# A change to a kernel

A Trainium2 kernel in raw Bass. Each change is traced through the code before it is run; then its result is given, and at the end why.

## The kernel

This version passes the check below. Parts that the changes do not touch are left out, as marked.

~~~python
from contextlib import ExitStack
import numpy as np
import concourse.bass as bass
from concourse import mybir
F32 = mybir.dt.float32
BF16 = mybir.dt.bfloat16
I32 = mybir.dt.int32
U32 = mybir.dt.uint32
ALU = mybir.AluOpType
ACT = mybir.ActivationFunctionType
AX = mybir.AxisListType
P = 128
N = 6250
E = 106250
F = 256
H = 8
# ... lines 17 to 21 left out
GT = P // H
NG = -(-E // (P * GT))
T = NG * GT
EP = T * P
ROW = F + 2 * H
L = 2 * T
NFIX = -(-T // P)
# ... lines 29 to 33 left out
CH = 2 * P
# ... lines 35 to 39 left out
def clear_semaphores(nc, sems):
# ... lines 41 to 46 left out
def build(nc, x, src_t, dst_t, dst_g, first_row, last_row, edge_b, W1, as1, ad1, We1, ae1, b1, W2, as2, ad2, We2,
          ae2, b2, Wqkv, bqkv, Wout, bout, rw1, rb1, rw2, rb2, ew1, eb1, ew2, eb2, ew3, eb3, out):
    with ExitStack() as top:
        def sb(name, shape, dt=F32, ctx=top):
            return ctx.enter_context(nc.sbuf_tensor(name, shape, dt))
        def pb(name, shape, ctx):
            return ctx.enter_context(nc.psum_tensor(name, shape, F32))
        def sem(name, ctx):
# ... lines 55 to 60 stand in the diff
        same = sb("same", [P, NG, P + 1], BF16)
        ends = sb("ends", [P, NG, 2, 2])
        begins = sb("begins", [P, L + 1], BF16)
        ends_sep = sb("ends_sep", [P, L + 1], BF16)
        ends_same = sb("ends_same", [P, L + 1], BF16)
        parts = sb("parts", [P, T, 2, 2])
        src_sb = sb("src_sb", [P, T + GT], I32)
        rel = sb("rel", [P, T])
# ... lines 69 to 74 stand in the diff
        wedge = sb("wedge", [P, 2, H, H])
        gbias = sb("gbias", [P, 2, 2])
        wq = sb("wq", [P, 2, F])
        bq = sb("bq", [P, F])
        vw = sb("vw", [P, 2, F])
# ... lines 80 to 82 left out
        prepare(nc, sb, pb, sem, locals())
        blocks(nc, sb, pb, sem, locals())
        for layer in range(2):
            edges(nc, sb, pb, sem, locals())
            join(nc, sb, pb, sem, locals())
        node = nc.dram_tensor("node", (NP, MW), F32).ap()
        mid = nc.dram_tensor("mid", (NP, MW), F32).ap()
# ... lines 90 to 95 left out
        front(nc, sb, pb, sem, locals())
        dispatch(nc, sb, pb, sem, locals())
        experts(nc, sb, pb, sem, locals())
def prepare(nc, sb, pb, sem, v):
    ident, sep, same = v["ident"], v["sep"], v["same"]
    begins, ends_sep, ends_same, fix_rows = v["begins"], v["ends_sep"], v["ends_same"], v["fix_rows"]
    src_sb, rel, islast, first_sb = v["src_sb"], v["rel"], v["islast"], v["first_sb"]
    row_iota, hsel = v["row_iota"], v["hsel"]
    wext, wedge, gbias = v["wext"], v["wedge"], v["gbias"]
    wq, bq, vw, bvw, cst = v["wq"], v["bq"], v["vw"], v["bvw"], v["cst"]
    with ExitStack() as ctx:
        def tmp(name, shape, dt=F32):
            return sb(name, shape, dt, ctx)
        dst_sb = tmp("dst_sb", [P, T], I32)
        first_b = tmp("first_b", [P, T], I32)
        last_b = tmp("last_b", [P, T], I32)
        dg = tmp("dg", [P, NG, P], I32)
        pcol = tmp("pcol", [P, 1], I32)
# ... lines 114 to 123 left out
        means = tmp("means", [P, 4])
        wv = tmp("wv", [P, 2, F])
        wvT = tmp("wvT", [P, 2, F])
        wo = tmp("wo", [P, 2, F])
        bv = tmp("bv", [P, 2])
# ... lines 129 to 134 stand in the diff
        s_in = sem("prep_in", ctx)
        s_iota = sem("prep_iota", ctx)
        s_same = sem("prep_same", ctx)
        s_sep = sem("prep_sep", ctx)
        s_ready = sem("prep_ready", ctx)
# ... lines 140 to 146 stand in the diff
            loads.append((to, of))
        load(dst_sb[:], v["dst_t"])
        load(src_sb[:, 0:T], v["src_t"])
        load(first_b[:], v["first_row"].broadcast_to((P, T)))
        load(last_b[:], v["last_row"].broadcast_to((P, T)))
        load(first_sb[:], v["first_row"])
        for b in range(NFIX):
            n = min(P, T - b * P)
            load(fix_rows[0:n, b:b + 1], v["first_row"][:, b * P:b * P + n].rearrange("a p -> p a"))
        for k in range(GT):
            load(dg[H * k:H * k + H], v["dst_g"][:, k, :].unsqueeze(0).broadcast_to((H, NG, P)))
        for l in range(2):
            W, a_s, a_d, W_e, a_e = ((v[f"{n}{l + 1}"]) for n in ("W", "as", "ad", "We", "ae"))
            load(wext[:, :, l, 0:F], W.rearrange("(a p) f -> p a f", p=P))
            for j, a in enumerate((a_s, a_d, a_e)):
                load(att[:, 3 * l + j, :], a.rearrange("(a h) c -> a (h c)", a=1).broadcast_to((P, F)))
# ... lines 163 to 168 left out
        load(bq[:], bqkv[:, 0:F].broadcast_to((P, F)))
        load(wv[:], Wqkv[:, 2 * F:3 * F].rearrange("(a p) f -> p a f", p=P))
        load(wo[:], v["Wout"].rearrange("(a p) f -> p a f", p=P))
        load(bo[:], v["bout"].rearrange("(a f) -> a f", a=1).broadcast_to((P, F)))
        for a in range(2):
            load(bv[:, a:a + 1], v["bqkv"].rearrange("(a p b) -> a p b", p=P, b=1)[4 + a])
        @block.sync
        def _(sp):
            for to, of in loads[0::2]:
                sp.dma_start(to, of).then_inc(s_in, 16)
        @block.scalar
# ... lines 180 to 185 stand in the diff
            nc.gpsimd.iota(irow[:], pattern=[[1, P]], base=0, channel_multiplier=0).then_inc(s_iota, 1)
            nc.gpsimd.iota(ihead[:].rearrange("p a (h c) -> p a h c", c=C), pattern=[[4, 2], [1, 4], [0, C]],
                           base=0, channel_multiplier=0).then_inc(s_iota, 1)
            nc.gpsimd.memset(cst[:, 0:1], -0.5)
            nc.gpsimd.memset(cst[:, 1:2], 0.5)
            nc.gpsimd.memset(cst[:, 2:4], 0.0)
            nc.gpsimd.memset(ones[:], 1.0).then_inc(s_iota, 1)
            pool.wait_ge(s_same, 1)
            nc.gpsimd.tensor_scalar(sep[:], same[:], BIG, -BIG, ALU.mult, ALU.add).then_inc(s_sep, 1)
        @block.vector
        def _(vec):
            vec.wait_ge(s_iota, 4)
            nc.vector.tensor_single_scalar(bits[:, 0:1], pcol[:], 3, ALU.logical_shift_right)
# ... lines 199 to 204 stand in the diff
            nc.vector.tensor_copy(bitsf[:, 0:3], bits[:])
            vec.drain()
            nc.vector.tensor_scalar(ident[:], row_iota[:], bitsf[:, 3:4], None, ALU.is_equal)
            nc.vector.tensor_scalar(bmask[:], row_iota[:, 0:H], bitsf[:, 2:3], None, ALU.is_equal)
            nc.vector.tensor_scalar(hsel[:], headf[:], bitsf[:, 1:2], None, ALU.is_equal)
            vec.wait_ge(s_in, 16 * len(loads))
            nc.vector.tensor_tensor(rel[:], dst_sb[:], first_b[:], ALU.subtract)
            nc.vector.tensor_tensor(islast[:], dst_sb[:], last_b[:], ALU.is_equal)
            nc.vector.memset(src_sb[:, T:T + GT], 0)
# ... lines 214 to 219 left out
            nc.vector.tensor_tensor(begins[:, 2:L:2], first_b[:, 1:T], last_b[:, 0:T - 1], ALU.not_equal)
            nc.vector.tensor_tensor(same[:, :, 1:P], dg[:, :, 1:P], dg[:, :, 0:P - 1], ALU.is_equal).then_inc(s_same, 1)
# ... lines 222 to 224 left out
            for l in range(2):
                for j, to in ((0, wext[:, :, l, F:F + H]), (1, wext[:, :, l, F + H:ROW])):
                    nc.vector.tensor_tensor(prod[:], wext[:, :, l, 0:F],
                                            att[:, 3 * l + j, :].unsqueeze(1).broadcast_to((P, 2, F)), ALU.mult)
# ... lines 229 to 235 left out
                nc.vector.tensor_tensor(wedge[:, l], we_h[:, l, :].unsqueeze(1).broadcast_to((P, H, H)),
                                        bmask[:].unsqueeze(2).broadcast_to((P, H, H)), ALU.mult)
# ... lines 238 to 247 left out
            nc.vector.memset(means[:, 3:4], 0.0).then_inc(s_ready, 1)
            vec.wait_ge(s_t, 1)
            nc.vector.tensor_copy(wvT[:], tp[:].rearrange("p (b f) -> p b f", b=2)).then_inc(s_tc, 1)
            vec.wait_ge(s_mm, 1)
            nc.vector.tensor_copy(vw[:], mm0[:].rearrange("p (b f) -> p b f", b=2))
            nc.vector.tensor_tensor(bvw[:], mm1[:, 0:F], bo[:], ALU.add)
        @block.tensor
        def _(pe):
            pe.wait_ge(s_ready, 1)
            for b in range(2):
# ... lines 258 to 263 stand in the diff
                    nc.tensor.matmul(mm0[:, a * F:a * F + F], wvT[:, b, a * P:a * P + P], wo[:, b, :],
                                     start=(b == 0), stop=(b == 1))
            for b in range(2):
                last = nc.tensor.matmul(mm1[:, 0:F], bvb[:, b, :], wo[:, b, :], start=(b == 0), stop=(b == 1))
            last.then_inc(s_mm, 1)
def blocks(nc, sb, pb, sem, v):
    ident, wext, cst = v["ident"], v["wext"], v["cst"]
    vw, kvw, x = v["vw"], v["kvw"], v["x"]
    table = v["table"][0]
    with ExitStack() as ctx:
        def tmp(name, shape, dt=F32):
            return sb(name, shape, dt, ctx)
# ... lines 276 to 303 left out
        turn = pb("turn", [P, 512], ctx)
        ps_row = [pb(f"ps_row{b}", [P, 512], ctx) for b in range(2)]
        ps_k = pb("ps_k", [P, 512], ctx)
        ps_kx = [pb(f"ps_kx{a}", [P, 512], ctx) for a in range(2)]
        ps_end = pb("ps_end", [P, 512], ctx)
        names = ("w_in", "x0", "x1", "mv", "rstd", "xn", "turned", "copied", "rectified", "row", "rowc", "k", "kc", "k2", "k2r",
                 "kx", "out0", "out1", "setup", "fin", "fins", "finp", "mask")
        s = {n: sem("blk_" + n, ctx) for n in names}
        ctx.callback(clear_semaphores, nc, list(s.values()))
        block = ctx.enter_context(nc.Block())
        def run(eng, step):
            for n in range(5):
                step(n, n % 4, n // 2)
            with eng.Fori(1, NCH // 4 - 1) as i:
                for k in range(1, 5):
                    step(4 * i + k, k % 4, 2 * i + k // 2)
            for n in range(NCH - 4, NCH):
                step(n, n % 4, n // 2, more=n < NCH - 1)
        @block.sync
        def _(sp):
            sp.dma_start(wk[:], v["Wqkv"][:, F:2 * F].rearrange("(a p) f -> p a f", p=P)).then_inc(s["w_in"], 16)
            sp.dma_start(bk[:], v["bqkv"].rearrange("(a f) -> a f", a=1)[:, F:2 * F].broadcast_to((P, F))).then_inc(s["w_in"], 16)
# ... lines 326 to 328 left out
            def fetch(n, q):
                sp.wait_ge(s["xn"], n + 1)
                sp.dma_start(xb[:, q], x[bass.ds(n * CH, CH), :].rearrange("(b p) f -> p b f", p=P)).then_inc(s[f"x{q}"], 16)
# ... lines 332 to 336 left out
        def _(pool):
            nc.gpsimd.iota(inode[:], pattern=[[P, NB]], base=0, channel_multiplier=1).then_inc(s["mask"], 1)
            with pool.Fori(0, NCH) as n:
                pool.wait_ge(s["mv"], n + 1)
                nc.gpsimd.tensor_tensor(rstd[:], epsb[:], cst[:, 0:1].broadcast_to((P, 2)), ALU.pow).then_inc(s["rstd"], 1)
            pool.wait_ge(s["fin"], 1)
            nc.gpsimd.tensor_tensor(inv[:], norm[:], cst[:, 1:2].broadcast_to((P, 2)), ALU.pow).then_inc(s["finp"], 1)
        @block.vector
        def _(vec):
# ... lines 346 to 378 left out
            def centre(n):
                vec.wait_ge(s["k"], n + 1)
                nc.vector.tensor_tensor(kc[:], ps_k[:].rearrange("p (b f) -> p b f", b=2),
                                        bk[:].unsqueeze(1).broadcast_to((P, 2, F)), ALU.add).then_inc(s["kc"], 1)
            def keys(n, q):
# ... lines 384 to 388 left out
                nc.vector.tensor_tensor(inv[:], inv[:], nmask[:, bass.ds(2 * n, 2)], ALU.mult)
# ... lines 390 to 395 left out
            def step(n, u, h, more=True):
                q = u % 2
                if more:
                    moments(1 - q, h + q)
                centre(n)
                if more:
                    normalise(n + 1, (u + 1) % 4)
                keys(n, q)
            moments(0, 0)
            normalise(0, 0)
            run(vec, step)
# ... lines 407 to 428 left out
        def _(act):
            def copy(n):
# ... lines 431 to 433 left out
                nc.scalar.activation(xnT[:], turn[:].rearrange("p (a n) -> p a n", a=2), ACT.Copy).then_inc(s["copied"], 1)
# ... lines 435 to 443 left out
            def rows(n, q, h):
# ... lines 445 to 447 left out
                for b in range(2):
                    op = nc.scalar.activation(row[:, q, b, :], ps_row[b][:, 0:ROW], ACT.Copy)
                op.then_inc(s["rowc"], 1)
                act.wait_ge(s["rowc"], n + 1)
                act.dma_start(table[bass.ds(n * CH, CH), :].rearrange("(b p) f -> p b f", p=P), row[:, q]
                              ).then_inc(s[f"out{q}"], 16)
            def step(n, u, h, more=True):
                squares(n)
                if more:
                    copy(n + 1)
                rows(n, u % 2, h)
                if more:
                    rectify(n + 1)
# ... lines 461 to 463 left out
            run(act, step)
# ... lines 465 to 467 left out
        def _(pe):
            def turns(n, u):
# ... lines 470 to 472 left out
                for a in range(2):
                    for b in range(2):
                        op = nc.tensor.transpose(turn[:, a * CH + b * P:a * CH + b * P + P], xn[:, u, b, a * P:a * P + P], ident[:])
# ... lines 476 to 503 left out
            def step(n, u, h, more=True):
                key_products(n)
                if not isinstance(n, int) or n > 0:
                    sums(n - 1, (u + 3) % 4, first=isinstance(n, int) and n == 1)
                if more:
                    turns(n + 1, (u + 1) % 4)
                row_products(n)
# ... lines 511 to 514 left out
            run(pe, step)
# ... lines 516 to 518 left out
            for b in range(2):
                for a in range(2):
                    nc.tensor.transpose(ps_end[:, b * F + a * P:b * F + a * P + P], kxs[:, a, b * P:b * P + P], ident[:])
            for a in range(2):
                nc.tensor.transpose(ps_k[0:1, a * P:a * P + P], kxs[:, a, F:F + 1], ident[:])
# ... lines 524 to 533 left out
def edges(nc, sb, pb, sem, v):
    layer = v["layer"]
    ident, acc, sep, same, ends = v["ident"], v["acc"], v["sep"], v["same"], v["ends"]
    parts, src_sb, rel, islast = v["parts"], v["src_sb"], v["rel"], v["islast"]
    first_sb, row_iota, wedge = v["first_sb"], v["row_iota"], v["wedge"]
    table = v["table"][layer]
    with ExitStack() as ctx:
        def tmp(name, shape, dt=F32):
            return sb(f"e{layer}_{name}", shape, dt, ctx)
        idx = tmp("idx", [P, 2, GT], I32)
        rows = [tmp(f"rows{q}", [P, GT, ROW]) for q in range(2)]
        win = tmp("win", [P, 2, GT, H])
# ... lines 546 to 551 stand in the diff
        peak = tmp("peak", [P, P])
        seg = tmp("seg", [P, P])
        less = tmp("less", [P, P])
        tot = tmp("tot", [P, P])
        prob = tmp("prob", [P, P])
# ... lines 557 to 566 stand in the diff
        ctx.callback(clear_semaphores, nc, [*s.values(), s_on])
        block = ctx.enter_context(nc.Block())
        def plain(eng):
            eng.wait_ge(s_on, 1)
        @block.sync
        def _(sp):
            first = [sp.alloc_register(f"e{layer}_sp{k}") for k in range(GT)]
            def fetch(g, q):
                sp.wait_ge(s["scores"], g + 1)
                plain(sp)
                sp.reg_load(first, first_sb[0:1, bass.ds(g * GT, GT)])
                for k in range(GT):
# ... lines 579 to 584 stand in the diff
        @block.gpsimd
        def _(pool):
            pool.sem_inc(s_on, 1)
            def gather(g, q):
                pool.wait_ge(s["idx"], g + 1)
                for k in range(GT):
                    pool.wait_ge(s["msg"], 16 * g + k + 1)
                    pool.nop(nofuse=True)
                    nc.gpsimd.indirect_dma_start(
                        out=rows[q][:, k, :], out_offset=None, in_=table,
                        in_offset=bass.IndirectOffsetOnAxis(ap=idx[:, q, k:k + 1], axis=0)).then_inc(s[f"rows{q}"], 16)
            with pool.Fori(0, NG // 2) as i:
                for q in range(2):
# ... lines 598 to 612 stand in the diff
                vec.wait_ge(s["sum"], 16 * g + 16 + k - 3)
                nc.vector.tensor_tensor(
                    msg[:, k % 4, :].rearrange("p (h c) -> p h c", c=C),
                    rows[q][:, k, 0:F].rearrange("p (h c) -> p h c", c=C),
                    ps_pr[q][:, H * k:H * k + H].unsqueeze(2).broadcast_to((P, H, C)), ALU.mult).then_inc(s["msg"], 1)
            def indices(g, q):
                nc.vector.tensor_copy(idx[:, q, :], src_sb[:, bass.ds(g * GT, GT)]).then_inc(s["idx"], 1)
            def leaky(g, q, i, more=True):
# ... lines 621 to 623 left out
                vec.wait_ge(s["scores"], g + 3)
# ... lines 625 to 629 left out
            def highest(g):
                nc.vector.tensor_copy(sepg[:], sep[:, bass.ds(g, 1), :].rearrange("p a b -> p (a b)"))
# ... lines 632 to 635 left out
            def less_highest(g):
# ... lines 637 to 639 left out
                nc.vector.tensor_copy(ends[:, bass.ds(g, 1), :, 0:1].rearrange("p a b c -> p (a b c)"), seg[:, 0:P:P - 1])
            def running(g, q):
                vec.wait_ge(s["ex"], g + 2)
                nc.vector.tensor_tensor_scan(run[q], same[:, bass.ds(g, 1), 0:P].rearrange("p a b -> p (a b)"), ex[q],
                                             0.0, ALU.mult, ALU.add)
                vec.drain()
            def whole(g, q):
                nc.vector.tensor_tensor_scan(tot[:, ::-1], sepg[:, 1:P + 1][:, ::-1], run[q][:, ::-1], -BIG, ALU.add, ALU.max)
                vec.drain()
                nc.vector.tensor_copy(ends[:, bass.ds(g, 1), :, 1:2].rearrange("p a b c -> p (a b c)"), tot[:, 0:P:P - 1])
                nc.vector.tensor_single_scalar(run[q], tot[:], 1e-16, ALU.add)
                vec.drain()
            def inverse(q):
                nc.vector.reciprocal(seg[:], run[q])
                vec.drain()
            def probability(g, q):
                if not isinstance(g, int) or g > 0:
                    vec.wait_ge(s["probT"], g)
                nc.vector.tensor_tensor(prob[:], ex[q], seg[:], ALU.mult).then_inc(s["prob"], 1)
            def step(g, q, i, softmax=True, ahead=True):
                n, p = g + 1, 1 - q
# ... lines 661 to 669 stand in the diff
                        highest(n)
# ... lines 671 to 677 stand in the diff
                        whole(n, p)
                    if softmax and k == 12:
                        inverse(p)
# ... lines 681 to 698 stand in the diff
            running(0, 0)
            whole(0, 0)
            inverse(0)
            probability(0, 0)
            with vec.Fori(0, NG // 2 - 1) as i:
                step(2 * i, 0, i)
                step(2 * i + 1, 1, i)
            step(NG - 2, 0, NG // 2 - 1, ahead=False)
            step(NG - 1, 1, NG // 2 - 1, softmax=False, ahead=False)
# ... lines 708 to 716 stand in the diff
            def window(g, k, at):
                act.wait_ge(s["window"], 16 * g + k + 1)
                act.wait_ge(s["sum"], 16 * g + 16 + k + 1)
                plain(act)
# ... lines 721 to 757 stand in the diff
                        pe.wait_ge(s["less"], g)
                    pe.wait_ge(s[f"win{q}"], 256 * i + 256)
                    pe.wait_ge(s[f"eattr{q}"], 16 * i + 16)
                    for a in range(2):
# ... lines 762 to 774 stand in the diff
            def turn_prob(g, q):
                pe.wait_ge(s["prob"], g + 1)
                nc.tensor.transpose(ps_pr[q][:, 0:P], prob[:], ident[:]).then_inc(s["probT"], 1)
            def total(g, q, k):
                pe.wait_ge(s["msg"], 16 * g + 32 + k + 1)
                pe.wait_ge(s["taken"], 16 * g + k + 1)
                for a in range(2):
                    op = nc.tensor.matmul(ps_sum[k % 4][:, a, 0:WIN], msg[:, k % 4, a * P:a * P + P], hot[:, q, k, :],
                                          start=(a == 0), stop=True, skip_group_check=True)
                op.then_inc(s["sum"], 1)
            def step(g, q, i, softmax=True, ahead=True):
# ... lines 786 to 806 stand in the diff
            ahead_of_all(0, 4)
            turn_alpha(0)
            turn_prob(0, 0)
            ahead_of_all(1, 3)
            with pe.Fori(0, NG // 2 - 1) as i:
                step(2 * i, 0, i)
                step(2 * i + 1, 1, i)
            step(NG - 2, 0, NG // 2 - 1, ahead=False)
            step(NG - 1, 1, NG // 2 - 1, softmax=False, ahead=False)
def join(nc, sb, pb, sem, v):
    layer, acc, ends, parts = v["layer"], v["acc"], v["ends"], v["parts"]
    ident, hsel, wext, gbias, fix_rows = v["ident"], v["hsel"], v["wext"], v["gbias"], v["fix_rows"]
    begins, sep, same = v["begins"], v["ends_sep"], v["ends_same"]
    result = v["table"][1] if layer == 0 else v["conv"]
    WIDTH = ROW if layer == 0 else F
    FUNC = ACT.Relu if layer == 0 else ACT.Identity
    Q = L // 4
    with ExitStack() as ctx:
        def tmp(name, shape, dt=F32):
            return sb(f"j{layer}_{name}", shape, dt, ctx)
# ... lines 827 to 830 left out
        ex, weight = fwd, mx
        inv = tmp("inv", [H, T])
        a = tmp("a", [P, L])
        b = tmp("b", [P, L])
        total = tmp("total", [P, 2, T])
        hT = tmp("hT", [P, 2, 2, CH])
        fixT = tmp("fixT", [P, 2, T])
        row = tmp("row", [P, 2, 2, WIDTH])
        fix = tmp("fix", [P, NFIX, WIDTH])
        ps = [pb(f"j{layer}_{q}", [P, 512], ctx) for q in range(4)]
        ps_row = [[pb(f"j{layer}_row{q}{k}", [P, 512], ctx) for k in range(2)] for q in range(2)]
        names = ("pick", "picked", "less", "ex", "weight", "inv", "spread", "taken", "total", "hT", "row", "rowc",
                 "out0", "out1", "fixT", "fix", "fixc", "put", "on")
        s = {n: sem(f"j{layer}_{n}", ctx) for n in names}
# ... lines 845 to 847 left out
        def _(sp):
            def store(n, q):
                sp.wait_ge(s["rowc"], n + 3)
                sp.dma_start(result[bass.ds(n * CH, CH), :].rearrange("(b p) f -> p b f", p=P), row[:, q]
# ... lines 852 to 857 left out
        def _(pool):
            pool.wait_ge(s["out0"], 16 * (HALF + 1))
            pool.wait_ge(s["out1"], 16 * HALF)
            for f in range(NFIX):
                n = min(P, T - f * P)
                pool.wait_ge(s["fixc"], f + 1)
                nc.gpsimd.indirect_dma_start(
                    out=result, out_offset=bass.IndirectOffsetOnAxis(ap=fix_rows[0:n, f:f + 1], axis=0),
                    in_=fix[0:n, f, :], in_offset=None).then_inc(s["put"], 16)
            pool.wait_ge(s["put"], 16 * NFIX)
        @block.tensor
        def _(pe):
            def pick(what, f):
# ... lines 871 to 873 left out
                for k in range(4):
                    m = H * (4 * f + k)
                    op = nc.tensor.matmul(ps[f][0:H, 2 * NG * k:2 * NG * k + 2 * NG], ident[:, m:m + H], ends[:, :, :, what],
                                          start=True, stop=True, skip_group_check=True)
                op.then_inc(s["pick"], 1)
            def spread(of, half, f, bank):
                nc.tensor.matmul(ps[bank][:, 0:Q], hsel[0:H, half, :], of[:, f * Q:f * Q + Q], start=True, stop=True
                                 ).then_inc(s["spread"], 1)
            def project(n, q):
                pe.wait_ge(s["hT"], n + 1)
                pe.wait_ge(s["rowc"], n + 1)
                for k in range(2):
                    for h in range(2):
                        if layer == 0:
                            op = nc.tensor.matmul(ps_row[q][k][:, 0:ROW], hT[:, q, h, k * P:k * P + P], wext[:, h, 1, :],
                                                  start=(h == 0), stop=(h == 1))
                        else:
                            op = nc.tensor.transpose(ps_row[q][k][:, h * P:h * P + P], hT[:, q, h, k * P:k * P + P], ident[:])
# ... lines 892 to 917 left out
            for f in range(NFIX):
                n = min(P, T - f * P)
# ... lines 920 to 925 left out
                for h in range(2):
                    if layer == 0:
                        op = nc.tensor.matmul(ps_row[slot][k][0:n, 0:ROW], fixT[:, h, f * P:f * P + n], wext[:, h, 1, :],
                                              start=(h == 0), stop=(h == 1))
                    else:
                        op = nc.tensor.transpose(ps_row[slot][k][0:n, h * P:h * P + P], fixT[:, h, f * P:f * P + n], ident[:])
                op.then_inc(s["fix"], 1)
        @block.scalar
        def _(act):
            def entries(t):
                return t.rearrange("p (g f k e) -> p f k g e", g=NG, f=4, k=4)
            def picked(what, f):
                act.wait_ge(s["pick"], 4 * what + f + 1)
                nc.scalar.activation(entries((mx, sm)[what][:])[:, f],
                                     ps[f][0:H, 0:Q].rearrange("p (k g e) -> p k g e", k=4, e=2), ACT.Copy
                                     ).then_inc(s["picked"], 1)
            def biased(n, q):
                act.wait_ge(s["row"], n + 1)
                act.wait_ge(s["on"], 1)
                for h in range(2):
                    op = nc.scalar.activation(hT[:, q, h, :], acc[:, h, bass.ds(n * CH, CH)], FUNC,
                                              bias=gbias[:, layer, h:h + 1])
                op.then_inc(s["hT"], 1)
            def rows(n, q, i):
# ... lines 950 to 952 left out
                for k in range(2):
                    op = nc.scalar.activation(row[:, q, k, :], ps_row[q][k][:, 0:WIDTH], ACT.Copy)
# ... lines 955 to 968 left out
            nc.scalar.activation(ex[:], top[:], ACT.Exp).then_inc(s["ex"], 1)
# ... lines 970 to 972 left out
            for h in range(2):
                act.wait_ge(s["total"], h + 1)
                op = nc.scalar.activation(fixT[:, h, :], total[:, h, :], FUNC, bias=gbias[:, layer, h:h + 1])
            op.then_inc(s["fixT"], 1)
            for f in range(NFIX):
                n = min(P, T - f * P)
                slot, k = divmod(f % 4, 2)
                act.wait_ge(s["fix"], f + 1)
                nc.scalar.activation(fix[0:n, f, :], ps_row[slot][k][0:n, 0:WIDTH], ACT.Copy).then_inc(s["fixc"], 1)
        @block.vector
        def _(vec):
# ... lines 984 to 990 left out
            vec.wait_ge(s["ex"], 1)
            nc.vector.tensor_tensor(weight[:], ex[:], sm[:], ALU.mult)
# ... lines 993 to 1002 left out
            for half in range(2):
                for f in range(4):
                    vec.wait_ge(s["spread"], 4 * half + f + 1)
                    nc.vector.tensor_tensor(
                        a[:, f * Q:f * Q + Q].rearrange("p (t e) -> p t e", e=2),
                        ps[f][:, 0:Q].rearrange("p (t e) -> p t e", e=2),
# ... lines 1009 to 1018 left out
            for half in range(2):
                for f in range(2):
                    vec.wait_ge(s["spread"], 8 + 2 * half + f + 1)
                    op = nc.vector.tensor_tensor(total[:, half, f * Q:f * Q + Q], total[:, half, f * Q:f * Q + Q],
                                                 ps[2 * half + f][:, 0:Q], ALU.mult)
                op.then_inc(s["total"], 1)
def run_chunks(eng, step):
    for n in range(-2, 5):
        step(n, 0, n)
    with eng.Fori(1, NCH // 4 - 1) as i:
        for k in range(1, 5):
            step(4 * i + k, i, k)
    for n in range(NCH - 4, NCH + 2):
        step(n, 0, n)
def there(n):
    return not isinstance(n, int) or 0 <= n < NCH
def front(nc, sb, pb, sem, v):
    ident, cst, wq, bq, vw, bvw, kvw = (v[k] for k in ("ident", "cst", "wq", "bq", "vw", "bvw", "kvw"))
    logits, x, conv, node = (v[k] for k in ("logits", "x", "conv", "node"))
    ew, eb, eb3 = v["ew"], v["eb"], v["eb3b"]
    with ExitStack() as ctx:
        def tmp(name, shape, dt=F32):
            return sb("f_" + name, shape, dt, ctx)
# ... lines 1042 to 1061 left out
        ps_x, ps_q2, ps_y, ps_q, ps_m, ps_r = (pb("f_ps_" + n, [P, 512], ctx) for n in ("x", "q2", "y", "q", "m", "r"))
# ... lines 1063 to 1065 left out
        s = {n: sem("f_" + n, ctx) for n in names}
# ... lines 1067 to 1072 left out
        later += [(eb3[:], v["eb3"].rearrange("(a e) f -> a e f", a=1).broadcast_to((P, NEXP, F)))]
        small = [(rw1[:], v["rw1"].rearrange("(a p) f -> p a f", p=P)),
                 (rb1[:], v["rb1"].rearrange("(p b) -> p b", b=1)), (rw2[:], v["rw2"]),
                 (rb2[:], v["rb2"].rearrange("(a f) -> a f", a=1).broadcast_to((P, NEXP)))]
# ... lines 1077 to 1080 left out
        def _(sp):
            def step(n, i, k):
                if isinstance(n, int) and 0 <= n < 5:
                    for to, of in later[n::5]:
                        sp.dma_start(to, of).then_inc(s["w_in"], 16)
                if there(n + 2):
                    q, at = (k + 2) % 2, (n + 2) * CH
                    sp.wait_ge(s["base"], n + 3)
                    sp.dma_start(xb[:, q], x[bass.ds(at, CH), :].rearrange("(b p) f -> p b f", p=P)).then_inc(s[f"x{q}"], 16)
                    sp.dma_start(cb[:, q], conv[bass.ds(at, CH), :].rearrange("(b p) f -> p b f", p=P)).then_inc(s[f"c{q}"], 16)
                if there(n - 1):
                    sp.wait_ge(s["x2"], n)
                    sp.dma_start(node[bass.ds((n - 1) * CH, CH), 0:F].rearrange("(b p) f -> p b f", p=P), x2[:, (k - 1) % 4]
                                 ).then_inc(s[f"x2{(k - 1) % 4}"], 16)
                    sp.wait_ge(s["yn"], n)
                    sp.dma_start(node[bass.ds((n - 1) * CH, CH), F:2 * F].rearrange("(b p) f -> p b f", p=P), yn[:, (k - 1) % 2]
                                 ).then_inc(s[f"y{(k - 1) % 2}"], 16)
# ... lines 1098 to 1105 left out
        def _(pool):
            def step(n, i, k):
                m, q, u = n + 2, (k + 2) % 2, (k + 2) % 4
                if there(m):
                    pool.wait_ge(s["eps"], m + 1)
                    nc.gpsimd.tensor_tensor(rstd[:, 0], eps[:, 0], cst[:, 0:1].broadcast_to((P, 2)), ALU.pow).then_inc(s["rstd"], 1)
                if there(n + 1):
                    pool.wait_ge(s["qss"], n + 2)
                    nc.gpsimd.tensor_tensor(qs[:, 4:6], qs[:, 2:4], cst[:, 1:2].broadcast_to((P, 2)), ALU.pow).then_inc(s["qsr"], 1)
                if there(m):
                    pool.wait_ge(s["xn"], m + 1)
                    if not isinstance(m, int):
                        pool.wait_ge(s[f"x2{u}"], 16 * (i + (k + 2) // 4))
                    elif m >= 4:
                        pool.wait_ge(s[f"x2{u}"], 16 * (m // 4))
                    nc.gpsimd.tensor_tensor(x2[:, u], xb[:, q], xn[:], ALU.add)
                    pool.drain()
                    pool.wait_ge(s[f"c{q}"], 16 * (2 * i + (k + 2) // 2) + 16)
                    nc.gpsimd.tensor_tensor(x2[:, u], x2[:, u], cb[:, q], ALU.add)
                    pool.drain()
                    nc.gpsimd.tensor_tensor(x2[:, u], x2[:, u], bvw[:].unsqueeze(1).broadcast_to((P, 2, F)), ALU.add
                                            ).then_inc(s["base"], 1)
                if there(n):
                    pool.wait_ge(s["eps2"], n + 1)
                    nc.gpsimd.tensor_tensor(rstd[:, 1], eps[:, 1], cst[:, 0:1].broadcast_to((P, 2)), ALU.pow).then_inc(s["rstd2"], 1)
            run_chunks(pool, step)
        @block.vector
        def _(vec):
# ... lines 1134 to 1146 left out
            def step(n, i, k):
# ... lines 1148 to 1153 left out
                if there(n + 1):
                    vec.wait_ge(s["q"], n + 2)
                    nc.vector.tensor_tensor(qc[:], ps_q[:].rearrange("p (b f) -> p b f", b=2),
                                            bq[:].unsqueeze(1).broadcast_to((P, 2, F)), ALU.add).then_inc(s["qc"], 1)
                if there(n - 2):
                    vec.wait_ge(s["lg"], n - 1)
                    nc.vector.tensor_tensor(logits[:, bass.ds(2 * n - 4, 2), :],
                                            ps_r[:, CH:CH + 2 * NEXP].rearrange("p (b e) -> p b e", b=2),
                                            rb2[:].unsqueeze(1).broadcast_to((P, 2, NEXP)), ALU.add).then_inc(s["lgc"], 1)
# ... lines 1163 to 1200 left out
        def _(act):
            def turned(ps, to, wait, at, done):
                act.wait_ge(s[wait], at)
                nc.scalar.activation(to, ps[:].rearrange("p (a m) -> p a m", a=2), ACT.Copy).then_inc(s[done], 1)
            def step(n, i, k):
                if there(n):
                    turned(ps_q2, q2T[:], "qt", n + 1, "qtc")
                if there(n + 1):
                    act.wait_ge(s["qc"], n + 2)
                    if there(n):
                        act.wait_ge(s["qt"], n + 1)
                    for b in range(2):
                        nc.scalar.activation(q2[:, b, :], qc[:, b, :], ACT.Square, accum_out=qs[:, b:b + 1])
                    act.drain()
                    for b in range(2):
                        op = nc.scalar.activation(q4[:, b, :], q2[:, b, :], ACT.Square, accum_out=qs[:, 2 + b:3 + b])
                    op.then_inc(s["qss"], 1)
                if there(n + 2):
                    if there(n):
                        act.wait_ge(s["mix"], n + 1)
                    turned(ps_x, xnT[:, k % 2], "xt", n + 4, "xtc")
                if there(n - 1):
                    turned(ps_y, yT[:], "yt", n, "ytc")
                    act.wait_ge(s["rh"], n)
                    nc.scalar.activation(rhT[:], ps_r[:, 0:CH], ACT.Relu, bias=rb1[:]).then_inc(s["rhc"], 1)
# ... lines 1226 to 1230 left out
        def _(pe):
# ... lines 1232 to 1236 left out
            def step(n, i, k):
# ... lines 1238 to 1289 left out
def dispatch(nc, sb, pb, sem, v):
    row_iota, logits, node = v["row_iota"], v["logits"], v["node"]
    who, owner = v["who"], v["owner"]
    RING = 3
    NQ = -(-NR // 4)
    with ExitStack() as ctx:
        def tmp(name, shape, dt=F32):
            return sb("d_" + name, shape, dt, ctx)
# ... lines 1298 to 1307 left out
        pcol = tmp("pcol", [P, 1], I32)
        pcolf = tmp("pcolf", [P, 2])
# ... lines 1310 to 1335 left out
        s_iota, s_less, s_ex, s_gap, s_e, s_sel, s_ps, s_hot, s_scaled, s_used, s_who, s_weight, s_stored = (
            sem("d_" + n, ctx) for n in ("iota", "less", "ex", "gap", "e", "sel", "ps", "hot", "scaled", "used", "who",
# ... lines 1338 to 1342 left out
        def _(sp):
            sp.wait_ge(s_weight, 1)
            sp.dma_start(node.rearrange("(b p) f -> p b f", p=P)[:, :, 2 * F:MW], weight[:]).then_inc(s_stored, 16)
            sp.wait_ge(s_stored, 16)
        @block.gpsimd
        def _(pool):
            nc.gpsimd.iota(pcol[:], pattern=[[0, 1]], base=0, channel_multiplier=1).then_inc(s_iota, 1)
            nc.gpsimd.iota(nodei[:], pattern=[[P, NB]], base=1, channel_multiplier=1).then_inc(s_iota, 1)
            nc.gpsimd.iota(it[:], pattern=[[TH, 2], [1, TH]], base=0, channel_multiplier=0).then_inc(s_iota, 1)
# ... lines 1352 to 1382 left out
        def _(vec):
# ... lines 1384 to 1402 left out
            vec.wait_ge(s_iota, 3)
# ... lines 1404 to 1479 left out
            for c in range(NQ):
                n, q, at = of_chunk(c), c % RING, 4 * c
# ... lines 1482 to 1487 left out
                nc.vector.tensor_tensor(
                    lane[:, q, 0:2 * n, :], row_iota[:].unsqueeze(1).broadcast_to((P, 2 * n, P)),
                    halff[:, 0, at:at + n, :].rearrange("p b j -> p (b j)").unsqueeze(2).broadcast_to((P, 2 * n, P)),
                    ALU.is_equal).then_inc(s_hot, 1)
# ... lines 1492 to 1507 left out
def experts(nc, sb, pb, sem, v):
    ident, node, mid, out = v["ident"], v["node"], v["mid"], v["out"]
# ... lines 1510 to 1513 left out
    with ExitStack() as ctx:
        def tmp(name, shape, dt=F32):
            return sb("x_" + name, shape, dt, ctx)
# ... lines 1517 to 1529 left out
        s = {n: sem("x_" + n, ctx) for n in names}
# ... lines 1531 to 1538 left out
        def _(pool):
            nc.gpsimd.memset(z[:, 0, :], 0.0).then_inc(s["on"], 1)
            def fetch(t, of):
# ... lines 1542 to 1544 left out
                nc.gpsimd.indirect_dma_start(
                    out=y[:, u, :], out_offset=None, in_=of,
                    in_offset=bass.IndirectOffsetOnAxis(ap=who[:, t:t + 1], axis=0)).then_inc(s[f"y{u}"], 16)
            def fetch_sums(t):
                nc.gpsimd.indirect_dma_start(
                    out=z[:, t - TH, :], out_offset=None, in_=mid,
                    in_offset=bass.IndirectOffsetOnAxis(ap=who[:, t:t + 1], axis=0)).then_inc(s["z"], 16)
# ... lines 1552 to 1601 left out
        def _(vec):
            regs = [vec.alloc_register(f"x_vec{k}") for k in range(RY + 2)]
            def weights(k, e):
                nc.vector.tensor_copy(w[:, k % 2].rearrange("p m a f -> p m (a f)"),
                                      ew[:, 0:2, bass.ds(e, 1)].rearrange("p m e a f -> p m (e a f)")).then_inc(s["w"], 1)
# ... lines 1607 to 1721 left out
        for part in ("w1", "b1", "w2", "b2") + (("w3", "b3") if to == "e" else ()):
# ... lines 1723 to 1733 left out
~~~

## The check

Each version is built for the chip and then run in the instruction-level simulator with its race detector on. The run must end, and the outputs must be finite and agree with the reference within bounds. A version can fail by a data race, a semaphore race, a deadlock, NaN or inf, wrong values, a read of memory that it has not written, or a refusal by the build. The simulator fills memory that was never written with NaN and refuses most reads of bytes that still belong to an earlier tile. The race detector takes semaphore waits and drains, with what follows from them, as order. Queue order serves between TensorE's matmuls and transposes, except in the row-tile case below; on another engine it does not order a compute instruction's write after an earlier compute instruction's read, whatever the distance. It also counts as data races, when nothing orders them, two engines on one PSUM bank and 32-partition quadrant, reads included; two matmuls from different row tiles of one tiling mode into one bank and quadrant; and two Pool instructions in which different Q7 cores both read or both write the same 16 partitions, the cores being counted from each operand's start partition. A wait on an engine's compute instruction covers its earlier compute instructions. Most reads of SBUF or PSUM bytes last written under another tensor's name are refused, padding included.

## Change 1, to the kernel above

~~~diff
--- before.py
+++ after.py
@@ -55,6 +55,7 @@
             return ctx.enter_context(nc.semaphore(name))
         table = [nc.dram_tensor(f"table{l}", (NP, ROW), F32).ap() for l in range(2)]
         conv = nc.dram_tensor("conv", (NP, F), F32).ap()
+        rel_rows = nc.dram_tensor("rel_rows", (T, P), F32).ap()
         ident = sb("ident", [P, P])
         acc = sb("acc", [P, 2, NP])
         sep = sb("sep", [P, NG, P + 1], BF16)
@@ -69,6 +70,7 @@
         islast = sb("islast", [P, T])
         first_sb = sb("first_sb", [1, T], I32)
         row_iota = sb("row_iota", [P, P])
+        pcolf = sb("pcolf", [P, 1])
         fix_rows = sb("fix_rows", [P, NFIX], I32)
         hsel = sb("hsel", [P, 2, P])
         wext = sb("wext", [P, 2, 2, ROW])
@@ -129,6 +131,8 @@
         bvb = tmp("bvb", [P, 2, P])
         ones = tmp("ones", [P, P])
         bo = tmp("bo", [P, F])
+        relT = tmp("relT", [P, NFIX, P])
+        rt = [pb(f"prep_r{b}", [P, 512], ctx) for b in range(2)]
         tp = pb("prep_t", [P, 512], ctx)
         mm0 = pb("prep_m0", [P, 512], ctx)
         mm1 = pb("prep_m1", [P, 512], ctx)
@@ -140,7 +144,9 @@
         s_t = sem("prep_transposed", ctx)
         s_tc = sem("prep_copied", ctx)
         s_mm = sem("prep_product", ctx)
-        ctx.callback(clear_semaphores, nc, [s_in, s_iota, s_same, s_sep, s_ready, s_t, s_tc, s_mm])
+        s_rel = sem("prep_rel", ctx)
+        s_stored = sem("prep_stored", ctx)
+        ctx.callback(clear_semaphores, nc, [s_in, s_iota, s_same, s_sep, s_ready, s_t, s_tc, s_mm, s_rel, s_stored])
         block = ctx.enter_context(nc.Block())
         loads = []
         def load(to, of):
@@ -180,6 +186,18 @@
         def _(act):
             for to, of in loads[1::2]:
                 act.dma_start(to, of).then_inc(s_in, 16)
+            full = T // P
+            act.wait_ge(s_rel, 2)
+            for b in range(2):
+                n = min(4, full - 4 * b)
+                nc.scalar.activation(relT[:, 4 * b:4 * b + n, :], rt[b][:, 0:n * P].rearrange("p (b e) -> p b e", b=n), ACT.Copy
+                                     ).then_inc(s_rel, 1)
+            nc.scalar.activation(relT[0:T - full * P, full, :], rt[1][0:T - full * P, (full - 4) * P:(full - 3) * P], ACT.Copy
+                                 ).then_inc(s_rel, 1)
+            act.wait_ge(s_rel, 5)
+            act.dma_start(v["rel_rows"][0:full * P, :].rearrange("(b p) e -> p b e", p=P), relT[:, 0:full, :]).then_inc(s_stored, 16)
+            act.dma_start(v["rel_rows"][full * P:T, :], relT[0:T - full * P, full, :]).then_inc(s_stored, 16)
+            act.wait_ge(s_stored, 32)
         @block.gpsimd
         def _(pool):
             nc.gpsimd.iota(pcol[:], pattern=[[0, 1]], base=0, channel_multiplier=1).then_inc(s_iota, 1)
@@ -199,6 +217,7 @@
             nc.vector.tensor_single_scalar(bits[:, 1:2], pcol[:], 7, ALU.bitwise_and)
             nc.vector.tensor_single_scalar(bits[:, 2:3], pcol[:], 4, ALU.logical_shift_right)
             nc.vector.tensor_copy(bitsf[:, 3:4], pcol[:])
+            nc.vector.tensor_copy(v["pcolf"][:], pcol[:])
             nc.vector.tensor_copy(row_iota[:], irow[:])
             nc.vector.tensor_copy(headf[:], ihead[:])
             vec.drain()
@@ -258,6 +277,11 @@
                 for a in range(2):
                     last = nc.tensor.transpose(tp[:, b * F + a * P:b * F + a * P + P], wv[:, a, b * P:b * P + P], ident[:])
             last.then_inc(s_t, 1)
+            for b in range(NFIX):
+                n = min(P, T - b * P)
+                last = nc.tensor.transpose(rt[b // 4][0:n, b % 4 * P:b % 4 * P + P], rel[:, b * P:b * P + n], ident[:])
+                if b % 4 == 3 or b == NFIX - 1:
+                    last.then_inc(s_rel, 1)
             pe.wait_ge(s_tc, 1)
             for a in range(2):
                 for b in range(2):
@@ -546,6 +570,7 @@
         eattr = tmp("eattr", [P, 2, 2, P])
         hot = tmp("hot", [P, 2, GT, WIN])
         hotT = tmp("hotT", [P, 4, P])
+        relb = tmp("relb", [P, 2, GT, P])
         sepg = tmp("sepg", [P, P + 1], BF16)
         al = tmp("al", [P, P])
         lr = tmp("lr", [P, P])
@@ -557,10 +582,11 @@
         msg = tmp("msg", [P, 4, F])
         ps_al = pb(f"e{layer}_ps_al", [P, 512], ctx)
         ps_pr = [pb(f"e{layer}_ps_pr{q}", [P, 512], ctx) for q in range(2)]
-        ps_hot = pb(f"e{layer}_ps_hot", [P, 512], ctx)
-        ex, run, iota = ([ps[:, P * c:P * c + P] for ps in ps_pr] for c in (1, 2, 3))
+        const = pb(f"e{layer}_const", [P, 512], ctx)
+        ex, run = ([ps[:, P * c:P * c + P] for ps in ps_pr] for c in (1, 2))
+        iota, pcol = const[:, 0:P], const[:, P:P + 1]
         ps_sum = [pb(f"e{layer}_ps_sum{q}", [P, 2, F], ctx) for q in range(4)]
-        names = ("idx", "rows0", "rows1", "win0", "win1", "eattr0", "eattr1", "hot", "hotT", "hotTc",
+        names = ("idx", "rows0", "rows1", "win0", "win1", "eattr0", "eattr1", "rel0", "rel1", "hotT", "part",
                  "scores", "leaky", "turned", "less", "ex", "prob", "probT", "msg", "sum", "window", "taken")
         s = {n: sem(f"e{layer}_{n}", ctx) for n in names}
         s_on = sem(f"e{layer}_on", ctx)
@@ -579,6 +605,8 @@
                     at = sp.snap(first[k], min_val=0, max_val=N)
                     sp.dma_start(win[:, q, k, :], table[bass.ds(at, P), F + H:ROW]).then_inc(s[f"win{q}"], 16)
                 sp.dma_start(eattr[:, q], v["edge_b"][:, bass.ds(g * 2, 2), :]).then_inc(s[f"eattr{q}"], 16)
+                sp.dma_start(relb[:, q], v["rel_rows"][bass.ds(g * GT, GT), :].unsqueeze(0).broadcast_to((P, GT, P))
+                             ).then_inc(s[f"rel{q}"], 16)
             with sp.Fori(0, NG // 2) as i:
                 for q in range(2):
                     fetch(2 * i + q, q)
@@ -598,15 +626,22 @@
                     gather(2 * i + q, q)
         @block.vector
         def _(vec):
-            def one_hots(g, q, r, at):
+            def one_hots(g, q, r, i):
                 if not isinstance(g, int) or g > 1:
                     vec.wait_ge(s["sum"], 16 * g + 4 * r - 12)
+                if r == 0:
+                    vec.wait_ge(s[f"rel{q}"], 16 * i + 16)
                 plain(vec)
-                nc.vector.tensor_copy(hot[:, q, 4 * r:4 * r + 4, P:P + 1],
-                                      islast[:, bass.ds(g * GT + 4 * r, 4)].unsqueeze(2))
-                nc.vector.tensor_tensor(hot[:, q, 4 * r:4 * r + 4, 0:P], iota[at].unsqueeze(1).broadcast_to((P, 4, P)),
-                                        rel[:, bass.ds(g * GT + 4 * r, 4)].unsqueeze(2).broadcast_to((P, 4, P)),
-                                        ALU.is_equal).then_inc(s["hot"], 1)
+                if r == 3:
+                    nc.vector.tensor_copy(hot[:, q, :, P:P + 1], islast[:, bass.ds(g * GT, GT)].unsqueeze(2))
+                nc.vector.tensor_tensor(hot[:, q, 4 * r:4 * r + 4, 0:P], iota.unsqueeze(1).broadcast_to((P, 4, P)),
+                                        rel[:, bass.ds(g * GT + 4 * r, 4)].unsqueeze(2).broadcast_to((P, 4, P)), ALU.is_equal)
+                if r == 0:
+                    vec.wait_ge(s["scores"], g + 2)
+                else:
+                    vec.wait_ge(s["part"], 3 * g + r)
+                nc.vector.tensor_tensor(hotT[:], relb[:, q, 4 * r:4 * r + 4, :], pcol.unsqueeze(2).broadcast_to((P, 4, P)),
+                                        ALU.is_equal).then_inc(s["hotT"], 1)
             def message(g, q, k):
                 if k == 0:
                     vec.wait_ge(s["probT"], g + 1)
@@ -661,9 +696,9 @@
                 for k in range(GT):
                     message(g, q, k)
                     if softmax and k == 1:
-                        one_hots(n, p, 3, q)
+                        one_hots(n, p, 3, None)
                     if ahead and k == 5:
-                        one_hots(g + 2, q, 0, q)
+                        one_hots(g + 2, q, 0, i + 1)
                     if softmax and k == 6:
                         leaky(n, p, i if p == 1 else i + 1, more=ahead)
                     if softmax and k == 7:
@@ -671,7 +706,7 @@
                     if softmax and k == 8:
                         less_highest(n)
                     if ahead and k == 9:
-                        one_hots(g + 2, q, 1, q)
+                        one_hots(g + 2, q, 1, i + 1)
                     if softmax and k == 10:
                         running(n, p)
                     if softmax and k == 11:
@@ -681,18 +716,18 @@
                     if softmax and k == 13:
                         probability(n, p)
                     if ahead and k == 14:
-                        one_hots(g + 2, q, 2, q)
+                        one_hots(g + 2, q, 2, i + 1)
             vec.sem_inc(s["msg"], 32)
             vec.wait_ge(s_on, 1)
-            for q in range(2):
-                nc.vector.tensor_copy(iota[q], row_iota[:])
+            nc.vector.tensor_copy(iota, row_iota[:])
+            nc.vector.tensor_copy(pcol, v["pcolf"][:])
             vec.drain()
             indices(0, 0)
             indices(1, 1)
             for r in range(4):
                 one_hots(0, 0, r, 0)
             for r in range(3):
-                one_hots(1, 1, r, 1)
+                one_hots(1, 1, r, 0)
             leaky(0, 0, 0)
             highest(0)
             less_highest(0)
@@ -708,9 +743,6 @@
         @block.scalar
         def _(act):
             first = [act.alloc_register(f"e{layer}_act{k}") for k in range(GT)]
-            def hot_copy(g, r):
-                act.wait_ge(s["hotT"], 4 * g + r + 1)
-                nc.scalar.activation(hotT[:], ps_hot[:].rearrange("p (k e) -> p k e", k=4), ACT.Copy).then_inc(s["hotTc"], 1)
             def exps(g, q):
                 act.wait_ge(s["less"], g + 1)
                 nc.scalar.activation(ex[q], less[:], ACT.Exp).then_inc(s["ex"], 1)
@@ -721,37 +753,24 @@
                 nc.scalar.activation(acc[:, :, bass.ds(at[k], P)], ps_sum[k % 4][:, :, 0:P], ACT.Copy).then_inc(s["window"], 1)
                 nc.scalar.activation(parts[:, bass.ds(g * GT + k, 1)].rearrange("p t a b -> p (t a) b"),
                                      ps_sum[k % 4][:, :, 0:P + 1:P], ACT.Copy).then_inc(s["taken"], 1)
-            def step(g, q, softmax=True, ahead=True):
+            def step(g, q, softmax=True):
                 act.reg_load(first, first_sb[0:1, bass.ds(g * GT, GT)])
                 at = [act.snap(first[k], min_val=0, max_val=N) for k in range(GT)]
                 for k in range(GT):
                     window(g, k, at)
-                    if softmax and k == 1:
-                        hot_copy(g + 1, 3)
                     if softmax and k == 8:
                         exps(g + 1, 1 - q)
-                    if ahead and k in (5, 9, 14):
-                        hot_copy(g + 2, {5: 0, 9: 1, 14: 2}[k])
             act.sem_inc(s["window"], 1)
             act.sem_inc(s["taken"], 4)
             act.sem_inc(s["ex"], 1)
-            for r in range(4):
-                hot_copy(0, r)
             exps(0, 0)
-            for r in range(3):
-                hot_copy(1, r)
             with act.Fori(0, NG // 2 - 1) as i:
                 step(2 * i, 0)
                 step(2 * i + 1, 1)
-            step(NG - 2, 0, ahead=False)
-            step(NG - 1, 1, softmax=False, ahead=False)
+            step(NG - 2, 0)
+            step(NG - 1, 1, softmax=False)
         @block.tensor
         def _(pe):
-            def turn_hot(g, q, r):
-                pe.wait_ge(s["hot"], 4 * g + r + 1)
-                for k in range(4):
-                    op = nc.tensor.transpose(ps_hot[:, k * P:k * P + P], hot[:, q, 4 * r + k, 0:P], ident[:])
-                op.then_inc(s["hotT"], 1)
             def scores(g, q, r, i):
                 if r == 0:
                     if not isinstance(g, int) or g > 0:
@@ -762,13 +781,12 @@
                         nc.tensor.matmul(ps_al[:, 64 * a:64 * a + 64], eattr[:, q, a, :],
                                          wedge[:, layer].rearrange("p b h -> p (b h)"), start=(a == 0), stop=False,
                                          skip_group_check=True)
-                pe.wait_ge(s["hotTc"], 4 * g + r + 1)
+                pe.wait_ge(s["hotT"], 4 * g + r + 1)
                 for k in range(4):
                     m = H * (4 * r + k)
                     op = nc.tensor.matmul(ps_al[:, m:m + H], hotT[:, k, :], win[:, q, 4 * r + k, :], start=False,
                                           stop=(r == 3 and k == 3), skip_group_check=True)
-                if r == 3:
-                    op.then_inc(s["scores"], 1)
+                op.then_inc(s["scores" if r == 3 else "part"], 1)
             def turn_alpha(g):
                 pe.wait_ge(s["leaky"], g + 1)
                 nc.tensor.transpose(ps_al[:, P:2 * P], lr[:], ident[:]).then_inc(s["turned"], 1)
@@ -786,21 +804,16 @@
                 n, p, m, j = g + 1, 1 - q, g + 2, i + 1
                 for k in range(GT):
                     total(g, q, k)
-                    if softmax and k == 1:
-                        turn_hot(n, p, 3)
                     if softmax and k == 2:
                         scores(n, p, 3, None)
                     if softmax and k == 6:
                         turn_alpha(n)
                     if ahead and k in (9, 10, 15):
                         scores(m, q, {9: 0, 10: 1, 15: 2}[k], j)
-                    if ahead and k in (5, 9, 14):
-                        turn_hot(m, q, {5: 0, 9: 1, 14: 2}[k])
                     if softmax and k == 13:
                         turn_prob(n, p)
             def ahead_of_all(g, rounds):
                 for r in range(rounds):
-                    turn_hot(g, g, r)
                     scores(g, g, r, 0)
             pe.sem_inc(s["sum"], 16)
             pe.sem_inc(s["scores"], 2)
~~~

### Trace

1. The hunks in order.
- Top level: new DRAM `rel_rows` (832 x 128) and new SBUF `pcolf` [P, 1].
- `prepare`: new `relT` (3584 B), two banks `rt`, and semaphores `s_rel` and `s_stored`, both cleared. ScalarE copies `rt` to `relT` and stores it. VectorE writes `pcolf`. TensorE transposes `rel` in 7 blocks.
- `edges` buffers: new `relb` [P, 2, 16, P]. `ps_hot` becomes `const`, holding `iota` and `pcol`. Semaphores `hot` and `hotTc` go; `rel0`, `rel1` and `part` come.
- SP: one more DMA per tile, into `relb`.
- `one_hots`: VectorE now writes `hotT` directly after a wait on `scores` or `part`; the last-row column is written only at r == 3.
- VectorE step and prologue: new last arguments, constants moved.
- ScalarE: `hot_copy` removed. TensorE: `turn_hot` removed, and `scores` waits on `hotT` and increments `part` or `scores`.

2. Constants: NG = ceil(106250 / 2048) = 52, T = 832, NFIX = 7, full = 6, with 64 rows left.

3. Does the transposed store cover every row? `rt[0]` takes blocks 0 to 3. `rt[1]` takes blocks 4, 5 and the 64-row block 6 at columns 256:384. The copies take n = 4, then n = 2, then `rt[1][0:64, 256:384]`. `s_rel` rises by 2 from TensorE (b = 3 and b = 6), then by 3 from ScalarE. `act.wait_ge(s_rel, 5)` precedes the two DMAs, and `act.wait_ge(s_stored, 32)` waits for both. ScalarE adds only after its wait at 2, so the two increment sources do not mix. `rel` is written by VectorE before the increment of `s_ready` that TensorE awaits. All 832 rows are written. PSUM holds 5 banks here.

4. Space in `edges`. PSUM: 1 + 2 + 1 + 4 = 8 banks, full but legal. SBUF in bytes, with NP = 6400 from the loop bounds of `run`.
- Persistent: 512 + 51200 + 2*13416 + 832 + 3*3330 + 13312 + 3392 + 3*3328 + 3328 - 3328 + 512 + 4 + 28 + 1024 + 4352 + 512 + 16 + 2048 + 1024 + 2048 = 127622. `bvw`, `kvw` and `cst` are on unprinted lines; at 1024 + 2048 + 16 the total is 130710.
- Local: 128 + 34816 + 1024 + 2048 + 16512 (WIN = 129) + 2048 + 16384 + 258 + 3584 + 4096 = 80898.
- Sum: 211608, against about 212,800 (the Trainium skill's SBUF page gives about 208 KiB usable). About 1.2 KB remains; small padding fits. The unprinted shapes leave a modest risk.

5. Operands. `iota` and `pcol` lie in PSUM, each paired with an SBUF input (`rel`, `relb`), so each `tensor_tensor` has one PSUM tensor input, which the Trainium skill's PSUM page allows. Only VectorE touches the bank of `const`. `pcolf` is written in `prepare`, copied to `pcol` in the `edges` prologue, and `vec.drain()` follows.

6. Can SP overwrite `relb[:, q]` under a reader? `fetch(g)` waits `scores` at g + 1. With the initial 2, that means scores(g-2, 3) is done. TensorE waited there for `hotT` at 4(g-2)+4, so VectorE had read all of that `relb` slot. Closed by `sp.wait_ge(s["scores"], g + 1)`.

7. Can the r == 3 copy of the `hot` column over 16 entries run too early? It waits `sum` at 16g, which is total(g-2, 15). The reader total(g, k) waits for a message issued after it. Closed.

8. Is `hotT` protected as a single buffer? Round (g, 0) follows (g-1, 3): `scores` stands at 2 + g then, and the wait is g + 2. Round (g, r > 0) follows (g, r-1): `part` stands at 3g + r then, and the wait is 3g + r. Data order is right on every round.

9. Does the steady loop progress? In step g, VectorE at k = 5 needs scores(g+1, 3), which TensorE issues at k = 2. At k = 9 it needs scores(g+2, 0), issued by TensorE at k = 9 after total(g, 9); message(g, 9) and `less_highest(g+1)` at k = 8 are already issued. At k = 14 it needs scores(g+2, 1), issued at k = 10. For g+1, r = 3, it needs scores(g+1, 2), issued at k = 15 of the previous step. The loop itself is live.

10. Does the prologue progress? VectorE order: `one_hots(0, 0, r, 0)` for r = 0..3, then `one_hots(1, 1, r, 0)` for r = 0..2, then `leaky(0, 0, 0)`, and much later `probability(0, 0)`.
TensorE order: `ahead_of_all(0, 4)`, `turn_alpha(0)`, `turn_prob(0, 0)`, `ahead_of_all(1, 3)`.
- (0, 0): waits `rel0` 16 and `scores` 2, met by `fetch(0)` and the initial 2. TensorE runs scores(0, 0), so `part` = 1.
- (0, 1), (0, 2), (0, 3) wait 1, 2, 3, and TensorE supplies each. After scores(0, 3), `part` = 3 and `scores` = 3.
- (1, 0): waits `scores` 3, met, and `rel1` 16 from `fetch(1)`, which needs only `scores` 2. `hotT` reaches 5.
- (1, 1): `vec.wait_ge(s["part"], 3 * g + r)` is a wait for 4. Only scores(1, 0) raises `part` to 4, and that lies in `ahead_of_all(1, 3)`.

11. Can TensorE reach it? It stands first at `pe.wait_ge(s["leaky"], g + 1)`, a wait for 1. The printed starting increments are `msg` 32, `window` 1, `taken` 4, `ex` 1, `sum` 16, `scores` 2 and `s_on`; none is `leaky` or `prob`. The body of `leaky` is partly left out, but VectorE issues it only after (1, 1) and (1, 2). Beyond it, `turn_prob(0, 0)` waits `prob` 1, given by `probability(0, 0)`, also later on VectorE. Both queues keep a wait ahead of what the other needs.

12. Was this cycle present before? There, `one_hots` waited only on `sum` (skipped for g <= 1) and `plain`, so VectorE passed all seven rounds without TensorE. The new `part` wait creates the cycle in layer 0, independent of timing.

13. Weighing: space is the only earlier risk, with the sum just inside the limit. `prepare` shows no fault. The forecast is that VectorE halts at `part` >= 4 with 3 reached, while TensorE halts at `leaky` >= 1, on every schedule: a deadlock.

Verdict before the run: it deadlocks (chance of passing: 3 in 100).

### Result

The version deadlocked.

~~~text
DeadlockException: Deadlock detected!
simulate(): machine quiescent with 14 timeline(s) still parked — deadlock:
  Core 0: DVE waits for PE, PE waits for DVE.
  The program has branches, so an instruction said to be still to come may never run.
  Core 0: DVE is stuck at I-2088 (TensorTensor, kernel.py:643): e0_part (Sem143) is 3 and must be >= 4. PE I-3723 (Matmult, kernel.py:787) would add 1, but comes 8 instructions after I-3711, where PE is stuck; 8 more instructions would add to it.
  Core 0: PE is stuck at I-3711 (Matmult, kernel.py:792): e0_leaky (Sem145) is 0 and must be >= 1. DVE I-2099 (TensorScalarPtr, kernel.py:664) would add 1, but comes 7 instructions after I-2088, where DVE is stuck; 3 more i
~~~

## Trying a fix

Steps 10 and 11 found it: DVE's `e0_part` wait, 3 against 4, is the one in `one_hots(1, 1, 1, 0)`; PE's `e0_leaky` wait, 0 against 1, is `turn_alpha(0)`. Because `scores(1, 1, 0, 0)` must follow `less` of tile 0, VectorE's rounds have to move, not TensorE's.

~~~diff
--- before.py
+++ after.py
@@ -727,6 +727,4 @@
             for r in range(4):
                 one_hots(0, 0, r, 0)
-            for r in range(3):
-                one_hots(1, 1, r, 0)
             leaky(0, 0, 0)
             highest(0)
@@ -736,4 +734,6 @@
             inverse(0)
             probability(0, 0)
+            for r in range(3):
+                one_hots(1, 1, r, 0)
             with vec.Fori(0, NG // 2 - 1) as i:
                 step(2 * i, 0, i)
~~~

After `probability(0, 0)` TensorE can pass `turn_alpha(0)`, `turn_prob(0, 0)` and `less` at 1, so scores(1, 0) and scores(1, 1) raise `part` to 4 and 5 as VectorE waits for them. The third round leads to 6, which `one_hots(n, p, 3, None)` awaits. No buffer or count changes, and the `hotT` waits stay. The risk is a race or wrong value later on that the deadlock hid, or a left-out line of `leaky`; both look small. Chance of passing: 87 in 100.

The patched version passed the check.

The run confirms that with VectorE's three rounds of tile 1 moved behind `probability(0, 0)` the kernel ends with right values and no race; it was not run on a chip. The patch cures the cycle and keeps the change. It gives up having those rounds issued ahead of tile 0's softmax. By the code, round (1, 0) could have stayed, since it waits only for `scores` 3, `rel1` 16 and the `s_on` that the rounds of tile 0 have already passed; that placement was not run. The two hunks were tested only together.

## Why change 1 failed

The rule comes from the code: two in-order queues deadlock when each holds a wait ahead of the increment that the other needs. In the earlier kernel `one_hots` skipped its `sum` wait for the first two tiles and ScalarE filled `hotT` in `hot_copy`, so VectorE could run ahead. A chip would hang too; the Trainium skill's page on debugging hangs names an unsatisfiable set of semaphore waits as a cause.

The trace in hindsight. The forecast of a deadlock was right, and steps 10 and 11 decided it.

Step 4 rested on left-out shapes for `bvw`, `kvw`, `cst` and on an inferred NP. That doubt about space is settled: the failing version built and ran, and the patched version changes no buffer. Step 11 did not see the whole body of `leaky`; the message confirms that its increment comes later on VectorE. The steady loop found live in step 9 and the `prepare` path of step 3 stand unchanged in the patched version, which ran to the end.

To carry over. When a change makes a producer wait for the consumer to free a single buffer, replay the prologue of both queues as well as the steady loop. Check that no round issued ahead waits for a consumer instruction that stands behind a wait on the producer's own later work.
